# A change to a kernel

A Trainium2 kernel in Tile for eight cores. Each change is traced through the code before it is run; then its result is given, and at the end why.

## The inputs

From the reference program:

~~~python
kernel_name = 'mk_xattn_ffn_d1_seqx_r2_7ba9de'
~~~

The reference program's inputs, by name, type and shape, before any split over the cores:

~~~text
x: bfloat16 [2, 2048, 512]
ctx_1024: bfloat16 [2, 128, 512]
L0_xattn_Wq: bfloat16 [512, 512]
L0_xattn_Wk: bfloat16 [512, 512]
L0_xattn_Wv: bfloat16 [512, 512]
L0_xattn_Wcq: bfloat16 [512, 512]
L0_xattn_Wck: bfloat16 [512, 512]
L0_xattn_Wcv: bfloat16 [512, 512]
L0_xattn_gamma: bfloat16 [512]
L0_xattn_beta: bfloat16 [512]
L0_xattn_W1: bfloat16 [512, 512]
L0_xattn_b1: bfloat16 [512]
L0_ffn_wg: bfloat16 [32, 512]
L0_ffn_w1: bfloat16 [32, 512, 512]
L0_ffn_w2: bfloat16 [32, 512, 512]
L0_ffn_w3: bfloat16 [32, 512, 512]
L0_ffn_sw1: bfloat16 [512, 512]
L0_ffn_sw2: bfloat16 [512, 512]
L0_ffn_sw3: bfloat16 [512, 512]
~~~

## The kernel

This version passes the check below. Parts that the changes do not touch are left out, as marked.

~~~python
import numpy as np
import ml_dtypes
from concourse import bass, mybir
BF = mybir.dt.bfloat16
F32 = mybir.dt.float32
I32 = mybir.dt.int32
U32 = mybir.dt.uint32
ALU = mybir.AluOpType
ACTF = mybir.ActivationFunctionType
AX = mybir.AxisListType
GROUPS = [list(range(8))]
CHIP = ("core_a", "core_b", "hbm")
CAP = 640
NTOK = 4096
SCALE = 1.0 / float(np.sqrt(512.0))
def input_shard_spec():
    return {
        "x": ("core_a", None, None),
        "ctx_1024": ("core_a", None, None),
        "L0_ffn_w1": (CHIP, None, None),
        "L0_ffn_w2": (CHIP, None, None),
        "L0_ffn_w3": (CHIP, None, None),
    }
def _consts():
    bf = ml_dtypes.bfloat16
    ident = np.eye(128, dtype=np.float32)
    U = np.triu(np.ones((128, 128), np.float32))
# ... lines 28 to 33 left out
    L = np.zeros((128, 128), np.float32)
# ... lines 35 to 53 left out
def kernel(tc, ins, outs):
# ... lines 55 to 57 left out
    W = {k[3:] if k.startswith("L0_") else k: v for k, v in ins.items()}
# ... lines 59 to 64 left out
    agd = nc.dram_tensor("agd", [NTOK, 512], BF)
    gatd = nc.dram_tensor("gatd", [NTOK, 512], BF)
    ypd = nc.dram_tensor("ypd", [NTOK + CAP, 512], BF)
    PS = tc.psum_pool(name="psum", bufs=1)
    pers = tc.sbuf_pool(name="pers", bufs=1)
    with pers as pp, PS as ps:
        def psS():
            return ps.tile([128, 512], F32, name="psS", tag="S", bufs=4)
        def psT():
            return ps.tile([128, 512], BF, name="psT", tag="T", bufs=2)
        def psO():
            return ps.tile([128, 512], F32, name="psO", tag="O", bufs=2)
        pid = nc.sync.partition_id()
        c = pid % 4
        ident = pp.tile([128, 128], BF, name="ident")
        nc.scalar.dma_start(out=ident[:], in_=ident_d[:, :])
        eps5 = pp.tile([128, 1], F32, name="eps5")
        eps3 = pp.tile([128, 1], F32, name="eps3")
# ... lines 83 to 85 left out
        xnT = pp.tile([128, 4, 512], BF, name="xnT")
        base = pp.tile([128, 4, 512], F32, name="base")
        wsend = pp.tile([128, 8, 4, 4], BF, name="wsend")
        wown = pp.tile([128, 8, 4, 4], BF, name="wown")
        ones = pp.tile([128, 128], BF, name="ones")
        nc.vector.memset(ones[:], 1.0)
        def loadw(name, pool, eng=nc.sync, tag=None, bufs=1):
            t = pool.tile([128, 4, 512], BF, name=name, tag=tag or name, bufs=bufs)
            eng.dma_start(out=t[:], in_=W[name].rearrange("(k p) h -> p k h", p=128))
            return t
        fr_cm = tc.sbuf_pool(name="front", bufs=1)
        at_cm = tc.sbuf_pool(name="attn", bufs=1, side="right")
        fp = fr_cm.__enter__()
        ap = at_cm.__enter__()
        xv = x[0].rearrange("(g i p) d -> i p g d", i=4, p=128)
        xk = [(fp if i == 0 else ap).tile([128, 4, 512], BF, name=f"xk{i}") for i in range(4)]
        def loadx(i):
            src = xv[bass.ds((c + i) % 4, 1)].rearrange("o p g d -> (o p) g d")
            nc.sync.dma_start(out=xk[i][:], in_=src)
        wk = loadw("xattn_Wk", ap, eng=nc.scalar, tag="raw", bufs=3)
        loadx(0)
        wq = loadw("xattn_Wq", ap, eng=nc.scalar)
        loadx(1)
        loadx(2)
        loadx(3)
        mask = ap.tile([128, 512], BF, name="mask")
        nc.sync.dma_start(out=mask[:], in_=mask_d[bass.ds(c, 1), :, :].rearrange("o p k -> (o p) k"))
        ctxs = ap.tile([128, 512], BF, name="ctxs")
        nc.sync.dma_start(out=ctxs[:], in_=W["ctx_1024"][0])
        wv = loadw("xattn_Wv", fp)
        wck = loadw("xattn_Wck", ap, tag="raw", bufs=3)
        wcq = loadw("xattn_Wcq", ap, tag="raw", bufs=3)
        gbc = fp.tile([128, 512], BF, name="gbc")
        bbc = fp.tile([128, 512], BF, name="bbc")
        gv, bv = W["xattn_gamma"], W["xattn_beta"]
        gT = fp.tile([128, 4], BF, name="gT")
        bT = fp.tile([128, 4], BF, name="bT")
        nc.sync.dma_start(out=gT[:], in_=gv.rearrange("(k p) -> p k", p=128), allow_slow_non_contiguous=True)
        nc.sync.dma_start(out=bT[:], in_=bv.rearrange("(k p) -> p k", p=128), allow_slow_non_contiguous=True)
        nc.sync.dma_start(out=gbc[:], in_=gv.rearrange("(o d) -> o d", o=1).to_broadcast([128, 512]))
        nc.sync.dma_start(out=bbc[:], in_=bv.rearrange("(o d) -> o d", o=1).to_broadcast([128, 512]))
        wcv = loadw("xattn_Wcv", ap, tag="raw", bufs=3)
        w1 = loadw("xattn_W1", ap, tag="raw", bufs=3)
        b1row = fp.tile([1, 512], BF, name="b1row")
        nc.sync.dma_start(out=b1row[:], in_=W["xattn_b1"].rearrange("(o d) -> o d", o=1))
        wgs = fp.tile([32, 512], BF, name="wgs")
        nc.sync.dma_start(out=wgs[:], in_=W["ffn_wg"][:, :])
        Um = pp.tile([128, 128], BF, name="Um")
        nc.sync.dma_start(out=Um[:], in_=U_d[:, :])
        Lm = pp.tile([128, 128], BF, name="Lm")
        nc.sync.dma_start(out=Lm[:], in_=L_d[:, :])
        slt = pp.tile([128, 20], F32, name="slt")
        nc.sync.dma_start(out=slt[:], in_=sl_d[:, :])
        zt = pp.tile([128, 512], BF, name="zt")
        nc.vector.memset(zt[:], 0.0)
        def load_expert(e, pool):
            res = []
            for nm in ("ffn_w1", "ffn_w3", "ffn_w2"):
                t = pool.tile([128, 4, 512], BF, name=f"{nm}_{e}")
                nc.sync.dma_start(out=t[:], in_=W[nm][e].rearrange("(k p) h -> p k h", p=128))
                res.append(t)
            return res
        def stats(pool, src, mv=None, tagp=""):
            st = pool.tile([128, 6], F32, name="st", tag="st", bufs=8)
            nc.vector.bn_stats(st[:], src)
            if mv is None:
                mv = pool.tile([128, 2], F32, name="mv", tag="mv", bufs=8)[:]
            nc.vector.bn_aggr(mv, st[:])
            return mv
        def rstd_of(pool, var, eps, n=1):
            lnv = pool.tile([128, n], F32, name=f"lnv{n}", tag=f"lnv{n}", bufs=8)
            nc.scalar.activation(lnv[:], var, ACTF.Ln, bias=eps)
            rs = pool.tile([128, n], F32, name=f"rs{n}", tag=f"rs{n}", bufs=8)
            nc.scalar.activation(rs[:], lnv[:], ACTF.Exp, scale=-0.5)
            return rs
        def nbias(pool, mean, rs, n=1):
            nbt = pool.tile([128, n], F32, name=f"nbt{n}", tag=f"nbt{n}", bufs=8)
            nc.vector.scalar_tensor_tensor(nbt[:], mean, -1.0, rs[:], ALU.mult, ALU.mult)
            return nbt
        def ln_act(pool, dst, src, mv, rs):
            nbt = nbias(pool, mv[:, 0:1], rs)
            nc.scalar.activation(dst, src, ACTF.Identity, bias=nbt[:], scale=rs[:])
        def ev_act(o, i):
            nc.scalar.copy(o, i)
        def ev_dve(o, i):
            nc.vector.tensor_copy(o, i)
        def transpose4(src, dstT, ev):
            pt = psT()
            for k in range(4):
                nc.tensor.transpose(pt[:, k * 128:(k + 1) * 128], src[:, k * 128:(k + 1) * 128], ident[:])
            ev(dstT, pt[:].rearrange("p (k s) -> p k s", k=4))
        def transpose_w(src, dst, ev):
            for dchunk in range(4):
                pt = psT()
                for k in range(4):
                    nc.tensor.transpose(pt[:, k * 128:(k + 1) * 128], src[:, k, dchunk * 128:(dchunk + 1) * 128], ident[:])
                ev(dst[:, dchunk, :], pt[:])
        h = [(fp if i == 0 else ap).tile([128, 4, 512], BF, name=f"h{i}") for i in range(4)]
        hT = ap.tile([128, 4, 2048], BF, name="hT")
        def ln0(i):
            mv = ap.tile([128, 4, 2], F32, name="mv4", tag="mv4", bufs=4)
            for g in range(4):
                stats(ap, xk[i][:, g, :], mv[:, g, :])
            rs = rstd_of(ap, mv[:, :, 1], eps5[:], 4)
            nbt = nbias(ap, mv[:, :, 0], rs, 4)
            for g in range(4):
                o, src = h[i][:, g, :], xk[i][:, g, :]
                if i == 2:
                    nc.scalar.activation(o, src, ACTF.Identity, bias=nbt[:, g:g + 1], scale=rs[:, g:g + 1])
                else:
                    eng = nc.gpsimd if i == 3 else nc.vector
                    eng.tensor_scalar(o, src, mv[:, g, 0:1], rs[:, g:g + 1], ALU.subtract, ALU.mult)
                col = g * 512 + i * 128
                transpose4(o, hT[:, :, col:col + 128], ev_dve if i == 2 else ev_act)
        wkT = ap.tile([128, 4, 512], BF, name="wkT", tag="wT")
        transpose_w(wk, wkT, ev_act)
        ln0(0)
        def hown(k):
            return hT[:, k, :].rearrange("p (g r) -> p g r", g=4)[:, :, 0:128]
        QT = ap.tile([128, 4, 512], BF, name="QT")
        for dd in range(4):
            po = psO()
            for k in range(4):
                nc.tensor.matmul(po[:], wq[:, k, dd * 128:(dd + 1) * 128], hown(k), start=(k == 0), stop=(k == 3))
            ev_act(QT[:, dd, :], po[:])
        ln0(1)
        QpT = ap.tile([128, 4, 512], BF, name="QpT")
        for f in range(4):
            po = psO()
            for k in range(4):
                nc.tensor.matmul(po[:], wkT[:, k, f * 128:(f + 1) * 128], QT[:, k, :], start=(k == 0), stop=(k == 3))
            nc.scalar.activation(QpT[:, f, :], po[:], ACTF.Copy, scale=SCALE)
        ln0(2)
        ln0(3)
        def prep():
            ctxT = ap.tile([128, 4, 128], BF, name="ctxT")
            transpose4(ctxs, ctxT[:], ev_dve)
            wcqT = ap.tile([128, 4, 512], BF, name="wcqT", tag="wT")
            transpose_w(wcq, wcqT, ev_act)
            KcT = ap.tile([128, 4, 128], BF, name="KcT")
            po = psO()
            for dd in range(4):
                for k in range(4):
                    nc.tensor.matmul(po[:, dd * 128:(dd + 1) * 128], wck[:, k, dd * 128:(dd + 1) * 128], ctxT[:, k, :], start=(k == 0), stop=(k == 3))
            ev_act(KcT[:].rearrange("p a b -> p (a b)"), po[:])
            Mr = ap.tile([128, 4, 128], BF, name="Mr")
            Mg = fp.tile([128, 4, 128], BF, name="Mg")
            po = psO()
            for ee in range(4):
                for k in range(4):
                    nc.tensor.matmul(po[:, ee * 128:(ee + 1) * 128], wcqT[:, k, ee * 128:(ee + 1) * 128], KcT[:, k, :], start=(k == 0), stop=(k == 3))
            nc.scalar.activation(Mr[:].rearrange("p a b -> p (a b)"), po[:], ACTF.Copy, scale=SCALE)
            for k in range(4):
                nc.gpsimd.tensor_scalar(Mg[:, k, :], Mr[:, k, :], gT[:, k:k + 1], None, ALU.mult)
            po = psO()
            for k in range(4):
                nc.tensor.matmul(po[0:1, 0:128], bT[:, k:k + 1], Mr[:, k, :], start=(k == 0), stop=(k == 3))
            bM = fp.tile([1, 128], BF, name="bM")
            nc.scalar.copy(bM[:], po[0:1, 0:128])
            Vc = fp.tile([128, 512], BF, name="Vc")
            po = psO()
            for k in range(4):
                nc.tensor.matmul(po[:], ctxT[:, k, :], wcv[:, k, :], start=(k == 0), stop=(k == 3))
            nc.vector.tensor_tensor(Vc[:], po[:], bbc[:], ALU.add)
            w1g = fp.tile([128, 4, 512], BF, name="w1g")
            for k in range(4):
                nc.gpsimd.tensor_scalar(w1g[:, k, :], w1[:, k, :], gT[:, k:k + 1], None, ALU.mult)
            po = psO()
            for k in range(4):
                nc.tensor.matmul(po[0:1, :], bT[:, k:k + 1], w1[:, k, :], start=(k == 0), stop=(k == 3))
            b1p = fp.tile([1, 512], BF, name="b1p")
            nc.vector.tensor_tensor(b1p[:], po[0:1, :], b1row[:], ALU.add)
            dg = fp.tile([128, 4, 128], BF, name="dg")
            for k in range(4):
                nc.gpsimd.tensor_scalar(dg[:, k, :], ident[:], gT[:, k:k + 1], None, ALU.mult)
            wgT = fp.tile([128, 4, 32], BF, name="wgT")
            pt = psT()
            for k in range(4):
                nc.tensor.transpose(pt[:, k * 32:(k + 1) * 32], wgs[:, k * 128:(k + 1) * 128], ident[0:32, 0:32])
            nc.vector.tensor_copy(wgT[:].rearrange("p a b -> p (a b)"), pt[:, 0:128])
            return Mg, bM, Vc, w1g, b1p, dg, wgT
        agv = agd.ap().rearrange("(r t p) f -> t p r f", t=4, p=128)
        def attend(j):
            ng = j + 1
            Ss = []
            mx = ap.tile([128, 4], F32, name="mx", tag="mx", bufs=4)
            for g in range(ng):
                S = psS()
                for k in range(4):
                    nc.tensor.matmul(S[:], QpT[:, k, j * 128:(j + 1) * 128], hT[:, k, g * 512:(g + 1) * 512], start=(k == 0), stop=(k == 3 and g < j))
                if g == j:
                    nc.tensor.matmul(S[:], ident[:], mask[:], start=False, stop=True)
                nc.vector.reduce_max(mx[:, g:g + 1], S[:], axis=AX.X, negate=True)
                Ss.append(S)
            if ng > 1:
                nb = ap.tile([128, 1], F32, name="nb", tag="nb", bufs=4)
                nc.vector.tensor_reduce(nb[:], mx[:, 0:ng], axis=AX.X, op=ALU.min)
                nb = nb[:]
            else:
                nb = mx[:, 0:1]
            P = ap.tile([128, 2048], BF, name="P", tag="P", bufs=2)
            ls = ap.tile([128, 4], F32, name="ls", tag="ls", bufs=4)
            PT = ap.tile([128, 16, 128], BF, name="PT", tag="PT", bufs=2)
            for g in range(ng):
                nc.scalar.activation(P[:, g * 512:(g + 1) * 512], Ss[g][:], ACTF.Exp, bias=nb, accum_out=ls[:, g:g + 1])
                transpose4(P[:, g * 512:(g + 1) * 512], PT[:, g * 4:(g + 1) * 4, :], ev_dve)
            if ng > 1:
                l = fp.tile([128, 1], F32, name="l", tag="l", bufs=4)
                nc.vector.reduce_sum(l[:], ls[:, 0:ng], axis=AX.X)
                l = l[:]
            else:
                l = ls[:, 0:1]
            epl = fp.tile([128, 1], F32, name="epl", tag="epl", bufs=4)
            nc.vector.scalar_tensor_tensor(epl[:], l, 1e-3, l, ALU.mult, ALU.mult)
            dl = fp.tile([128, 128], BF, name="dl", tag="dl", bufs=4)
            nc.vector.tensor_scalar(dl[:], ident[:], l, None, ALU.mult)
            po = psO()
            nk = 4 * ng
            for dd in range(4):
                for kt in range(nk):
                    g, i = kt // 4, kt % 4
                    nc.tensor.matmul(po[:, dd * 128:(dd + 1) * 128], h[i][:, g, dd * 128:(dd + 1) * 128], PT[:, kt, :], start=(kt == 0), stop=(kt == nk - 1))
            oT = fp.tile([128, 4, 128], BF, name="oT", tag="oT", bufs=4)
            ev_act(oT[:].rearrange("p a b -> p (a b)"), po[:])
            return oT, epl, dl
        att = {}
        cross = []
        def chain(j, cc):
            psC = psO if j < 2 else psS
            oT, epl, dl = att[j]
            Mg, bM, Vc, w1g, b1p, dg, wgT = cross
            po = psC()
            for k in range(4):
                nc.tensor.matmul(po[:], oT[:, k, :], wv[:, k, :], start=(k == 0), stop=False)
            nc.tensor.matmul(po[:], dl[:], h[0][:, j, :], start=False, stop=True)
            mv = stats(fp, po[:])
            rs = rstd_of(fp, mv[:, 1:2], epl[:])
            xh = fp.tile([128, 512], BF, name="xh", tag="xh", bufs=4)
            ln_act(fp, xh[:], po[:], mv, rs)
            xhT = fp.tile([128, 4, 128], BF, name="xhT", tag="xhT", bufs=4)
            transpose4(xh, xhT[:], ev_act)
            yield
            sc = psC()
            for k in range(4):
                nc.tensor.matmul(sc[:, 0:128], xhT[:, k, :], Mg[:, k, :], start=(k == 0), stop=False)
            nc.tensor.matmul(sc[:, 0:128], ones[0:1, :], bM[:], start=False, stop=True)
            nb2 = fp.tile([128, 1], F32, name="nb2", tag="nb2", bufs=4)
            nc.vector.reduce_max(nb2[:], sc[:, 0:128], axis=AX.X, negate=True)
            pc = fp.tile([128, 128], BF, name="pc", tag="pc", bufs=4)
            l2 = fp.tile([128, 1], F32, name="l2", tag="l2", bufs=4)
            nc.scalar.activation(pc[:], sc[:, 0:128], ACTF.Exp, bias=nb2[:], accum_out=l2[:])
            nc.vector.reciprocal(l2[:], l2[:])
            nc.vector.tensor_scalar(pc[:], pc[:], l2[:], None, ALU.mult)
            pt = psT()
            nc.tensor.transpose(pt[:, 0:128], pc[:], ident[:])
            pcT = fp.tile([128, 128], BF, name="pcT", tag="pcT", bufs=4)
            ev_dve(pcT[:], pt[:, 0:128])
            yield
            pa = psC()
            nc.tensor.matmul(pa[:], pcT[:], Vc[:], start=True, stop=False)
            for k in range(4):
                nc.tensor.matmul(pa[:, k * 128:(k + 1) * 128], xhT[:, k, :], dg[:, k, :], start=False, stop=(k == 3))
            mv = stats(fp, pa[:])
            rs = rstd_of(fp, mv[:, 1:2], eps3[:])
            xh2 = fp.tile([128, 512], BF, name="xh2", tag="xh", bufs=4)
            ln_act(fp, xh2[:], pa[:], mv, rs)
            xh2T = fp.tile([128, 4, 128], BF, name="xh2T", tag="xhT", bufs=4)
            transpose4(xh2, xh2T[:], ev_act)
            h3 = fp.tile([128, 512], BF, name="h3r", tag="h3r", bufs=3)
            nc.gpsimd.tensor_tensor(h3[:], xh2[:], gbc[:], ALU.mult)
            nc.gpsimd.tensor_tensor(h3[:], h3[:], bbc[:], ALU.add)
            yield
            pf = psC()
            for k in range(4):
                nc.tensor.matmul(pf[:], xh2T[:, k, :], w1g[:, k, :], start=(k == 0), stop=False)
            nc.tensor.matmul(pf[:], ones[0:1, :], b1p[:], start=False, stop=True)
            fh = fp.tile([128, 512], F32, name="fh", tag="fh", bufs=2)
            nc.vector.scalar_tensor_tensor(fh[:], pf[:], 0.0, h3[:], ALU.max, ALU.add)
            mv = stats(fp, fh[:])
            rs = rstd_of(fp, mv[:, 1:2], eps3[:])
            xh3 = fp.tile([128, 512], BF, name="xh3", tag="xh3", bufs=4)
            ln_act(fp, xh3[:], fh[:], mv, rs)
            nc.gpsimd.tensor_tensor(xh3[:], xh3[:], gbc[:], ALU.mult)
            nc.gpsimd.tensor_tensor(xh3[:], xh3[:], bbc[:], ALU.add)
            nc.vector.scalar_tensor_tensor(base[:, j, :], xh3[:], 0.0, xk[0][:, j, :], ALU.max, ALU.add)
            yield
            mv = stats(fp, base[:, j, :])
            rs = rstd_of(fp, mv[:, 1:2], eps5[:])
            xn = fp.tile([128, 512], BF, name="xn", tag="xn", bufs=4)
            ln_act(fp, xn[:], base[:, j, :], mv, rs)
            cc.remote_dma_broadcast_einops(agv[j], xn[:], remote_sem=cc.sems[j], repeat="R p f -> S p R f")
            transpose4(xn, xnT[:, :, j * 128:(j + 1) * 128], ev_dve)
            yield
            lg = psC()
            for k in range(4):
                nc.tensor.matmul(lg[:, 0:32], xnT[:, k, j * 128:(j + 1) * 128], wgT[:, k, :], start=(k == 0), stop=(k == 3))
            lgs = lg[:, 0:32]
            gs = fp.tile([128, 8], F32, name="gs", tag="gs", bufs=2)
            nc.vector.tensor_reduce(gs[:], lgs.rearrange("p (g e) -> p g e", g=8), axis=AX.X, op=ALU.max)
            g8 = fp.tile([128, 8], F32, name="g8", tag="g8", bufs=2)
            nc.vector.max(g8[:], gs[:])
            nmx = fp.tile([128, 1], F32, name="nmx", tag="nmx", bufs=4)
            nc.vector.tensor_scalar(nmx[:], g8[:, 0:1], -1.0, None, ALU.mult)
            ex = fp.tile([128, 32], F32, name="ex", tag="ex", bufs=2)
            Z = fp.tile([128, 1], F32, name="Z", tag="Z", bufs=4)
            nc.scalar.activation(ex[:], lgs, ACTF.Exp, bias=nmx[:], accum_out=Z[:])
            pen = fp.tile([128, 8], F32, name="pen", tag="pen", bufs=2)
            nc.vector.tensor_scalar(pen[:], gs[:], g8[:, 3:4], -1e30, ALU.is_lt, ALU.mult)
            ml = fp.tile([128, 8, 4], F32, name="ml", tag="ml", bufs=2)
            nc.vector.tensor_tensor(ml[:], lgs.rearrange("p (g e) -> p g e", g=8), pen[:].unsqueeze(2).to_broadcast([128, 8, 4]), ALU.add)
            m8 = fp.tile([128, 8], F32, name="m8", tag="m8", bufs=2)
# ... lines 397 to 399 left out
            we = fp.tile([128, 32], F32, name="we", tag="we", bufs=2)
            ss = fp.tile([128, 1], F32, name="ss", tag="ss", bufs=4)
            nc.vector.scalar_tensor_tensor(we[:], mlf, m8[:, 3:4], ex[:], ALU.is_ge, ALU.mult, accum_out=ss[:])
            nc.vector.scalar_tensor_tensor(ss[:], Z[:], 1e-9, ss[:], ALU.mult, ALU.add)
            nc.vector.reciprocal(ss[:], ss[:])
            nc.vector.tensor_scalar(wsend[:, :, j, :], we[:].rearrange("p (g e) -> p g e", g=8), ss[:], None, ALU.mult)
            yield
        iotaA = pp.tile([128, 32, 128], BF, name="iotaA")
        iotaB = pp.tile([128, 20, 128], BF, name="iotaB")
        codeB = pp.tile([128, 32, 4], BF, name="codeB")
        np1 = pp.tile([128, 1], F32, name="np1")
        def iotas():
            nc.gpsimd.iota(iotaA[:], pattern=[[1, 32], [0, 128]], base=0, channel_multiplier=0, allow_small_or_imprecise_dtypes=True)
            nc.gpsimd.iota(iotaB[:], pattern=[[1, 20], [0, 128]], base=0, channel_multiplier=0, allow_small_or_imprecise_dtypes=True)
            nc.gpsimd.iota(codeB[:], pattern=[[1, 32], [0, 4]], base=0, channel_multiplier=0, allow_small_or_imprecise_dtypes=True)
            nc.gpsimd.iota(np1[:], pattern=[[0, 1]], base=1, channel_multiplier=1, allow_small_or_imprecise_dtypes=True)
        with tc.collective(replica_groups=GROUPS, shared_outs=[agd[:, :], wown[:]], sems=5) as cc:
            att[0] = attend(0)
            att[1] = attend(1)
            cross.extend(prep())
            iotas()
            gens = {}
            def step(j):
                if j not in gens:
                    gens[j] = chain(j, cc)
                next(gens[j])
            step(0)
            att[2] = attend(2)
            step(0)
            step(1)
            att[3] = attend(3)
            at_cm.__exit__(None, None, None)
            b1_cm = tc.sbuf_pool(name="back1", bufs=1, side="right", reuse_waits="tile")
            b1 = b1_cm.__enter__()
            xe = b1.tile([128, 20, 512], BF, name="xe")
            xw2 = load_w = None
            exw = [None] * 4
            b2_cm = None
            rest1 = {}
            b2_cm = tc.sbuf_pool(name="back2", bufs=1, side="right", reuse_waits="tile")
            ex2t = [[b1.tile([128, 4, 512], BF, name=f"ffn{n}_{e}") for n in (1, 3, 2)] for e in (2, 3)]
            b1b = dict(
                xeT=[b1.tile([128, 4, CAP], BF, name=f"xeT{n}") for n in range(2)],
                hE=[b1.tile([128, 4, CAP], BF, name=f"hE{n}") for n in range(2)],
            )
            sgt = [b1.tile([128, 512], BF, name=f"sg{n}") for n in range(3)]
            yot = [b1.tile([128, 512], BF, name=f"yo{n}") for n in range(6)]
            b2 = b2_cm.__enter__()
            sw1 = loadw("ffn_sw1", b2)
            sw3 = loadw("ffn_sw3", b2)
            sw2 = loadw("ffn_sw2", b2)
            exw[0] = load_expert(0, b2)
            ypf = ypd.ap()[0:NTOK, :].rearrange("(p a) d -> p a d", p=128)
            for z in range(4):
                nc.sync.dma_start(out=ypf[:, z * 8:(z + 1) * 8, :], in_=zt[:].unsqueeze(1).to_broadcast([128, 8, 512]))
            exw[1] = load_expert(1, b2)
            for e in (2, 3):
                exw[e] = ex2t[e - 2]
                for t, nm in zip(exw[e], ("ffn_w1", "ffn_w3", "ffn_w2")):
                    nc.sync.dma_start(out=t[:], in_=W[nm][e].rearrange("(k p) h -> p k h", p=128))
            for j in (0, 1, 2, 0, 1, 2, 3, 0, 1, 2, 3, 0, 1, 2, 3, 1, 2, 3, 2, 3, 3):
                step(j)
            cc.remote_dma_broadcast_einops(
                wown[:].rearrange("p r j e -> p r (j e)"), wsend[:].rearrange("p r j e -> p r (j e)"),
                remote_sem=cc.sems[4], rearrange="R p S f -> S p R f")
            cc.wait_inc(cc.sems[4], 16, acquire=[wown[:]])
            for j in range(4):
                cc.wait_inc(cc.sems[j], 16, acquire=[agd[:, :]])
        fr_cm.__exit__(None, None, None)
        rt_cm = tc.sbuf_pool(name="route", bufs=1, reuse_waits="tile")
        idr = pp.tile([128, 3, 20], F32, name="idr")
        idf = pp.tile([128, 20], F32, name="idf")
        emp = pp.tile([128, 20], F32, name="emp")
        wsl = pp.tile([128, 20], F32, name="wsl")
        gi = [pp.tile([128, 5], I32, name=f"gi{e}") for e in range(4)]
        si = [pp.tile([128, 5], I32, name=f"si{e}") for e in range(4)]
        with rt_cm as rp:
            M = rp.tile([128, 128], BF, name="M")
# ... lines 478 to 481 left out
            Cb = rp.tile([128, 128], BF, name="Cb")
# ... lines 483 to 486 left out
            pf_ = rp.tile([128, 128], F32, name="pf_")
            nc.vector.scalar_tensor_tensor(pf_[:], M[:], -8192.0, pps[:, 0:128], ALU.mult, ALU.add)
            pi = rp.tile([128, 128], I32, name="pi")
            nc.vector.tensor_scalar(pi[:], pf_[:], 8191.0, None, ALU.add)
            lo_i = rp.tile([128, 128], I32, name="lo_i")
            hi_i = rp.tile([128, 128], I32, name="hi_i")
            lo = rp.tile([128, 128], BF, name="lo")
            hi = rp.tile([128, 128], BF, name="hi")
            nc.vector.tensor_scalar(hi_i[:], pi[:], 5, None, ALU.arith_shift_right)
            nc.vector.tensor_copy(hi[:], hi_i[:])
            B0 = rp.tile([128, 20, 128], BF, name="B0")
            nc.vector.tensor_tensor(B0[:], iotaB[:], hi[:].unsqueeze(1).to_broadcast([128, 20, 128]), ALU.is_equal)
            B = rp.tile([128, 3, 20, 128], BF, name="B")
# ... lines 500 to 502 left out
            A = rp.tile([128, 32, 128], BF, name="A")
# ... lines 504 to 527 left out
        cnt = dict(sg=0, yo=0)
        def rot(lst, key):
            t = lst[cnt[key] % len(lst)]
            cnt[key] += 1
            return t
# ... lines 533 to 543 left out
        for t in range(4):
# ... lines 545 to 547 left out
            nc.vector.tensor_tensor(base[:, t, :], po[:], base[:, t, :], ALU.add)
        def expert(e):
            w1e, w3e, w2e = exw[e]
            xeT = b1b["xeT"][e % 2]
# ... lines 552 to 582 left out
        with tl_cm as tp:
            ev = [tp.tile([128, 8, 512], BF, name=f"ev{t}") for t in range(4)]
# ... lines 585 to 588 left out
            with gt_cm as gp:
                ga = [gp.tile([128, 8, 512], BF, name=f"ga{t}") for t in range(4)]
                ypv = ypd.ap()[0:NTOK, :].rearrange("(s t p) f -> t s p f", t=4, p=128)
                ov = out[:, :, :].rearrange("b (j c p) d -> j b p c d", j=4, c=4)
                with tc.collective(replica_groups=GROUPS, shared_outs=[t[:] for t in ev] + [t[:] for t in ga], sems=8) as cc:
# ... lines 594 to 597 left out
                    for t in range(4):
# ... lines 599 to 602 left out
                        fin = tp.tile([128, 512], BF, name="fin", tag="fin", bufs=4)
# ... lines 604 to 611 left out
~~~

## The check

Each version is built for the chip and then run in the instruction-level simulator with its race detector on. The run must end, and the outputs must be finite and agree with the reference within bounds. A version can fail by a data race, a semaphore race, a deadlock, NaN or inf, wrong values, a read of memory that it has not written, or a refusal by the build. The simulator fills memory that was never written with NaN and refuses most reads of bytes that still belong to an earlier tile. Tile gives a tile its slot at its first write; tiles of one tag take their slots in the order in which the code first writes them, while other ready work may be reordered; a deadlock over slots is found when the kernel is built. The race detector takes semaphore waits and drains, with what follows from them, as order. Queue order serves between TensorE's matmuls and transposes, except in the row-tile case below; on another engine it does not order a compute instruction's write after an earlier compute instruction's read, whatever the distance. It also counts as data races, when nothing orders them, two engines on one PSUM bank and 32-partition quadrant, reads included; two matmuls from different row tiles of one tiling mode into one bank and quadrant; and two Pool instructions in which different Q7 cores both read or both write the same 16 partitions, the cores being counted from each operand's start partition. A wait on an engine's compute instruction covers its earlier compute instructions. Most reads of SBUF or PSUM bytes last written under another tensor's name are refused, padding included.

## Change 1, to the kernel above

~~~diff
--- before.py
+++ after.py
@@ -104,8 +104,8 @@
             nc.sync.dma_start(out=xk[i][:], in_=src)
         wk = loadw("xattn_Wk", ap, eng=nc.scalar, tag="raw", bufs=3)
         loadx(0)
-        wq = loadw("xattn_Wq", ap, eng=nc.scalar)
         loadx(1)
+        wq = loadw("xattn_Wq", ap)
         loadx(2)
         loadx(3)
         mask = ap.tile([128, 512], BF, name="mask")
@@ -128,6 +128,8 @@
         w1 = loadw("xattn_W1", ap, tag="raw", bufs=3)
         b1row = fp.tile([1, 512], BF, name="b1row")
         nc.sync.dma_start(out=b1row[:], in_=W["xattn_b1"].rearrange("(o d) -> o d", o=1))
+        brow = fp.tile([1, 512], BF, name="brow")
+        nc.sync.dma_start(out=brow[:], in_=bv.rearrange("(o d) -> o d", o=1))
         wgs = fp.tile([32, 512], BF, name="wgs")
         nc.sync.dma_start(out=wgs[:], in_=W["ffn_wg"][:, :])
         Um = pp.tile([128, 128], BF, name="Um")
@@ -187,16 +189,11 @@
             for g in range(4):
                 stats(ap, xk[i][:, g, :], mv[:, g, :])
             rs = rstd_of(ap, mv[:, :, 1], eps5[:], 4)
-            nbt = nbias(ap, mv[:, :, 0], rs, 4)
             for g in range(4):
-                o, src = h[i][:, g, :], xk[i][:, g, :]
-                if i == 2:
-                    nc.scalar.activation(o, src, ACTF.Identity, bias=nbt[:, g:g + 1], scale=rs[:, g:g + 1])
-                else:
-                    eng = nc.gpsimd if i == 3 else nc.vector
-                    eng.tensor_scalar(o, src, mv[:, g, 0:1], rs[:, g:g + 1], ALU.subtract, ALU.mult)
+                o = h[i][:, g, :]
+                nc.vector.tensor_scalar(o, xk[i][:, g, :], mv[:, g, 0:1], rs[:, g:g + 1], ALU.subtract, ALU.mult)
                 col = g * 512 + i * 128
-                transpose4(o, hT[:, :, col:col + 128], ev_dve if i == 2 else ev_act)
+                transpose4(o, hT[:, :, col:col + 128], ev_act)
         wkT = ap.tile([128, 4, 512], BF, name="wkT", tag="wT")
         transpose_w(wk, wkT, ev_act)
         ln0(0)
@@ -229,41 +226,59 @@
                     nc.tensor.matmul(po[:, dd * 128:(dd + 1) * 128], wck[:, k, dd * 128:(dd + 1) * 128], ctxT[:, k, :], start=(k == 0), stop=(k == 3))
             ev_act(KcT[:].rearrange("p a b -> p (a b)"), po[:])
             Mr = ap.tile([128, 4, 128], BF, name="Mr")
-            Mg = fp.tile([128, 4, 128], BF, name="Mg")
+            Mg = ap.tile([128, 4, 128], BF, name="Mg")
             po = psO()
             for ee in range(4):
                 for k in range(4):
                     nc.tensor.matmul(po[:, ee * 128:(ee + 1) * 128], wcqT[:, k, ee * 128:(ee + 1) * 128], KcT[:, k, :], start=(k == 0), stop=(k == 3))
             nc.scalar.activation(Mr[:].rearrange("p a b -> p (a b)"), po[:], ACTF.Copy, scale=SCALE)
             for k in range(4):
-                nc.gpsimd.tensor_scalar(Mg[:, k, :], Mr[:, k, :], gT[:, k:k + 1], None, ALU.mult)
+                nc.vector.tensor_scalar(Mg[:, k, :], Mr[:, k, :], gT[:, k:k + 1], None, ALU.mult)
             po = psO()
             for k in range(4):
                 nc.tensor.matmul(po[0:1, 0:128], bT[:, k:k + 1], Mr[:, k, :], start=(k == 0), stop=(k == 3))
-            bM = fp.tile([1, 128], BF, name="bM")
+            bM = ap.tile([1, 128], BF, name="bM")
             nc.scalar.copy(bM[:], po[0:1, 0:128])
+            po = psO()
+            nc.tensor.matmul(po[:, 0:128], ones[0:1, :], bM[:], start=True, stop=True)
+            bMb = fp.tile([128, 128], F32, name="bMb")
+            nc.scalar.copy(bMb[:], po[:, 0:128])
+            Mgc = fp.tile([128, 4, 128], BF, name="Mgc")
+            po = psO()
+            for k in range(4):
+                nc.tensor.matmul(po[:, 0:128], ones[:], Mg[:, k, :], start=(k == 0), stop=(k == 3))
+            for k in range(4):
+                nc.vector.scalar_tensor_tensor(Mgc[:, k, :], po[:, 0:128], -1.0 / 512.0, Mg[:, k, :], ALU.mult, ALU.add)
             Vc = fp.tile([128, 512], BF, name="Vc")
             po = psO()
             for k in range(4):
                 nc.tensor.matmul(po[:], ctxT[:, k, :], wcv[:, k, :], start=(k == 0), stop=(k == 3))
             nc.vector.tensor_tensor(Vc[:], po[:], bbc[:], ALU.add)
-            w1g = fp.tile([128, 4, 512], BF, name="w1g")
-            for k in range(4):
-                nc.gpsimd.tensor_scalar(w1g[:, k, :], w1[:, k, :], gT[:, k:k + 1], None, ALU.mult)
+            Cg = fp.tile([128, 4, 512], BF, name="Cg")
+            for k in range(4):
+                nc.gpsimd.tensor_scalar(Cg[:, k, :], gbc[:], -1.0 / 512.0, None, ALU.mult)
+                kk = slice(k * 128, (k + 1) * 128)
+                nc.vector.scalar_tensor_tensor(Cg[:, k, kk], ident[:], gT[:, k:k + 1], Cg[:, k, kk], ALU.mult, ALU.add)
+            w1g = ap.tile([128, 4, 512], BF, name="w1g")
+            for k in range(4):
+                nc.vector.tensor_scalar(w1g[:, k, :], w1[:, k, :], gT[:, k:k + 1], None, ALU.mult)
+            po = psO()
+            for k in range(4):
+                nc.tensor.matmul(po[:], ones[:], w1g[:, k, :], start=(k == 0), stop=(k == 3))
+            w1c = fp.tile([128, 4, 512], BF, name="w1c")
+            for k in range(4):
+                nc.vector.scalar_tensor_tensor(w1c[:, k, :], po[:], -1.0 / 512.0, w1g[:, k, :], ALU.mult, ALU.add)
             po = psO()
             for k in range(4):
                 nc.tensor.matmul(po[0:1, :], bT[:, k:k + 1], w1[:, k, :], start=(k == 0), stop=(k == 3))
             b1p = fp.tile([1, 512], BF, name="b1p")
             nc.vector.tensor_tensor(b1p[:], po[0:1, :], b1row[:], ALU.add)
-            dg = fp.tile([128, 4, 128], BF, name="dg")
-            for k in range(4):
-                nc.gpsimd.tensor_scalar(dg[:, k, :], ident[:], gT[:, k:k + 1], None, ALU.mult)
             wgT = fp.tile([128, 4, 32], BF, name="wgT")
             pt = psT()
             for k in range(4):
                 nc.tensor.transpose(pt[:, k * 32:(k + 1) * 32], wgs[:, k * 128:(k + 1) * 128], ident[0:32, 0:32])
             nc.vector.tensor_copy(wgT[:].rearrange("p a b -> p (a b)"), pt[:, 0:128])
-            return Mg, bM, Vc, w1g, b1p, dg, wgT
+            return Mgc, bMb, Vc, Cg, w1c, b1p, wgT
         agv = agd.ap().rearrange("(r t p) f -> t p r f", t=4, p=128)
         def attend(j):
             ng = j + 1
@@ -277,6 +292,7 @@
                     nc.tensor.matmul(S[:], ident[:], mask[:], start=False, stop=True)
                 nc.vector.reduce_max(mx[:, g:g + 1], S[:], axis=AX.X, negate=True)
                 Ss.append(S)
+                yield
             if ng > 1:
                 nb = ap.tile([128, 1], F32, name="nb", tag="nb", bufs=4)
                 nc.vector.tensor_reduce(nb[:], mx[:, 0:ng], axis=AX.X, op=ALU.min)
@@ -289,6 +305,7 @@
             for g in range(ng):
                 nc.scalar.activation(P[:, g * 512:(g + 1) * 512], Ss[g][:], ACTF.Exp, bias=nb, accum_out=ls[:, g:g + 1])
                 transpose4(P[:, g * 512:(g + 1) * 512], PT[:, g * 4:(g + 1) * 4, :], ev_dve)
+                yield
             if ng > 1:
                 l = fp.tile([128, 1], F32, name="l", tag="l", bufs=4)
                 nc.vector.reduce_sum(l[:], ls[:, 0:ng], axis=AX.X)
@@ -299,7 +316,7 @@
             nc.vector.scalar_tensor_tensor(epl[:], l, 1e-3, l, ALU.mult, ALU.mult)
             dl = fp.tile([128, 128], BF, name="dl", tag="dl", bufs=4)
             nc.vector.tensor_scalar(dl[:], ident[:], l, None, ALU.mult)
-            po = psO()
+            po = psS()
             nk = 4 * ng
             for dd in range(4):
                 for kt in range(nk):
@@ -307,74 +324,107 @@
                     nc.tensor.matmul(po[:, dd * 128:(dd + 1) * 128], h[i][:, g, dd * 128:(dd + 1) * 128], PT[:, kt, :], start=(kt == 0), stop=(kt == nk - 1))
             oT = fp.tile([128, 4, 128], BF, name="oT", tag="oT", bufs=4)
             ev_act(oT[:].rearrange("p a b -> p (a b)"), po[:])
-            return oT, epl, dl
+            att[j] = (oT, epl, dl)
+            yield
         att = {}
         cross = []
         def chain(j, cc):
             psC = psO if j < 2 else psS
             oT, epl, dl = att[j]
-            Mg, bM, Vc, w1g, b1p, dg, wgT = cross
+            Mgc, bMb, Vc, Cg, w1c, b1p, wgT = cross
+            def small(name):
+                return fp.tile([128, 1], F32, name=name, tag=name, bufs=4)
+            pat = psC()
+            for d in range(4):
+                dd = slice(d * 128, (d + 1) * 128)
+                for k in range(4):
+                    nc.tensor.matmul(pat[:, dd], wv[:, k, dd], oT[:, k, :], start=(k == 0), stop=False)
+                nc.tensor.matmul(pat[:, dd], h[0][:, j, dd], dl[:], start=False, stop=True)
             po = psC()
             for k in range(4):
                 nc.tensor.matmul(po[:], oT[:, k, :], wv[:, k, :], start=(k == 0), stop=False)
             nc.tensor.matmul(po[:], dl[:], h[0][:, j, :], start=False, stop=True)
+            aT = fp.tile([128, 4, 128], BF, name="aT", tag="aT", bufs=4)
+            ev_act(aT[:].rearrange("p a b -> p (a b)"), pat[:])
             mv = stats(fp, po[:])
-            rs = rstd_of(fp, mv[:, 1:2], epl[:])
-            xh = fp.tile([128, 512], BF, name="xh", tag="xh", bufs=4)
-            ln_act(fp, xh[:], po[:], mv, rs)
-            xhT = fp.tile([128, 4, 128], BF, name="xhT", tag="xhT", bufs=4)
-            transpose4(xh, xhT[:], ev_act)
+            lv = small("lv")
+            nc.scalar.activation(lv[:], mv[:, 1:2], ACTF.Ln, bias=epl[:])
+            r1 = small("r1")
+            nc.scalar.activation(r1[:], lv[:], ACTF.Exp, scale=-0.5)
+            s1 = small("s1")
+            nc.scalar.activation(s1[:], lv[:], ACTF.Exp, scale=0.5)
+            ep2 = small("ep2")
+            nc.vector.scalar_tensor_tensor(ep2[:], s1[:], 1e-3, s1[:], ALU.mult, ALU.mult)
             yield
             sc = psC()
             for k in range(4):
-                nc.tensor.matmul(sc[:, 0:128], xhT[:, k, :], Mg[:, k, :], start=(k == 0), stop=False)
-            nc.tensor.matmul(sc[:, 0:128], ones[0:1, :], bM[:], start=False, stop=True)
-            nb2 = fp.tile([128, 1], F32, name="nb2", tag="nb2", bufs=4)
-            nc.vector.reduce_max(nb2[:], sc[:, 0:128], axis=AX.X, negate=True)
+                nc.tensor.matmul(sc[:, 0:128], aT[:, k, :], Mgc[:, k, :], start=(k == 0), stop=(k == 3))
+            sct = fp.tile([128, 128], F32, name="sct", tag="sct", bufs=4)
+            nc.vector.scalar_tensor_tensor(sct[:], sc[:, 0:128], r1[:], bMb[:], ALU.mult, ALU.add)
+            nb2 = small("nb2")
+            nc.vector.reduce_max(nb2[:], sct[:], axis=AX.X, negate=True)
             pc = fp.tile([128, 128], BF, name="pc", tag="pc", bufs=4)
-            l2 = fp.tile([128, 1], F32, name="l2", tag="l2", bufs=4)
-            nc.scalar.activation(pc[:], sc[:, 0:128], ACTF.Exp, bias=nb2[:], accum_out=l2[:])
+            l2 = small("l2")
+            nc.scalar.activation(pc[:], sct[:], ACTF.Exp, bias=nb2[:], accum_out=l2[:])
             nc.vector.reciprocal(l2[:], l2[:])
-            nc.vector.tensor_scalar(pc[:], pc[:], l2[:], None, ALU.mult)
+            nc.vector.tensor_scalar(pc[:], pc[:], l2[:], s1[:], ALU.mult, ALU.mult)
+            pbt = psC()
+            pb = psC()
+            for d in range(4):
+                dd = slice(d * 128, (d + 1) * 128)
+                for k in range(4):
+                    nc.tensor.matmul(pbt[:, dd], Cg[:, k, dd], aT[:, k, :], start=(k == 0 and d == 0), stop=False)
+            for k in range(4):
+                nc.tensor.matmul(pb[:], aT[:, k, :], Cg[:, k, :], start=(k == 0), stop=False)
             pt = psT()
             nc.tensor.transpose(pt[:, 0:128], pc[:], ident[:])
             pcT = fp.tile([128, 128], BF, name="pcT", tag="pcT", bufs=4)
             ev_dve(pcT[:], pt[:, 0:128])
             yield
-            pa = psC()
-            nc.tensor.matmul(pa[:], pcT[:], Vc[:], start=True, stop=False)
-            for k in range(4):
-                nc.tensor.matmul(pa[:, k * 128:(k + 1) * 128], xhT[:, k, :], dg[:, k, :], start=False, stop=(k == 3))
-            mv = stats(fp, pa[:])
-            rs = rstd_of(fp, mv[:, 1:2], eps3[:])
-            xh2 = fp.tile([128, 512], BF, name="xh2", tag="xh", bufs=4)
-            ln_act(fp, xh2[:], pa[:], mv, rs)
-            xh2T = fp.tile([128, 4, 128], BF, name="xh2T", tag="xhT", bufs=4)
-            transpose4(xh2, xh2T[:], ev_act)
-            h3 = fp.tile([128, 512], BF, name="h3r", tag="h3r", bufs=3)
-            nc.gpsimd.tensor_tensor(h3[:], xh2[:], gbc[:], ALU.mult)
-            nc.gpsimd.tensor_tensor(h3[:], h3[:], bbc[:], ALU.add)
+            nc.tensor.matmul(pb[:], pcT[:], Vc[:], start=False, stop=True)
+            for d in range(4):
+                dd = slice(d * 128, (d + 1) * 128)
+                nc.tensor.matmul(pbt[:, dd], Vc[:, dd], pcT[:], start=False, stop=(d == 3))
+            bTt = fp.tile([128, 4, 128], BF, name="bTt", tag="bTt", bufs=4)
+            mv = stats(fp, pb[:])
+            ev_act(bTt[:].rearrange("p a b -> p (a b)"), pbt[:])
+            lv = small("lv")
+            nc.scalar.activation(lv[:], mv[:, 1:2], ACTF.Ln, bias=ep2[:])
+            s2 = fp.tile([128, 1], BF, name="s2", tag="s2", bufs=4)
+            nc.scalar.activation(s2[:], lv[:], ACTF.Exp, scale=0.5)
+            ep3 = small("ep3")
+            nc.vector.scalar_tensor_tensor(ep3[:], s2[:], 1e-3, s2[:], ALU.mult, ALU.mult)
+            pt = psT()
+            nc.tensor.transpose(pt[0:1, 0:128], s2[:], ident[:])
+            s2r = fp.tile([1, 128], BF, name="s2r", tag="s2r", bufs=4)
+            ev_dve(s2r[:], pt[0:1, 0:128])
             yield
             pf = psC()
-            for k in range(4):
-                nc.tensor.matmul(pf[:], xh2T[:, k, :], w1g[:, k, :], start=(k == 0), stop=False)
-            nc.tensor.matmul(pf[:], ones[0:1, :], b1p[:], start=False, stop=True)
-            fh = fp.tile([128, 512], F32, name="fh", tag="fh", bufs=2)
-            nc.vector.scalar_tensor_tensor(fh[:], pf[:], 0.0, h3[:], ALU.max, ALU.add)
+            pg = psC()
+            for k in range(4):
+                nc.tensor.matmul(pf[:], bTt[:, k, :], w1c[:, k, :], start=(k == 0), stop=False)
+            nc.tensor.matmul(pf[:], s2r[:], b1p[:], start=False, stop=True)
+            for k in range(4):
+                nc.tensor.matmul(pg[:], bTt[:, k, :], Cg[:, k, :], start=(k == 0), stop=False)
+            nc.tensor.matmul(pg[:], s2r[:], brow[:], start=False, stop=True)
+            fr = fp.tile([128, 512], BF, name="fr", tag="fr", bufs=3)
+            nc.scalar.activation(fr[:], pf[:], ACTF.Relu)
+            fh = fp.tile([128, 512], F32, name="fh", tag="fh", bufs=3)
+            nc.vector.tensor_tensor(fh[:], pg[:], fr[:], ALU.add)
             mv = stats(fp, fh[:])
-            rs = rstd_of(fp, mv[:, 1:2], eps3[:])
-            xh3 = fp.tile([128, 512], BF, name="xh3", tag="xh3", bufs=4)
-            ln_act(fp, xh3[:], fh[:], mv, rs)
-            nc.gpsimd.tensor_tensor(xh3[:], xh3[:], gbc[:], ALU.mult)
-            nc.gpsimd.tensor_tensor(xh3[:], xh3[:], bbc[:], ALU.add)
-            nc.vector.scalar_tensor_tensor(base[:, j, :], xh3[:], 0.0, xk[0][:, j, :], ALU.max, ALU.add)
-            yield
+            rs = rstd_of(fp, mv[:, 1:2], ep3[:])
+            yield
+            t1 = fp.tile([128, 512], BF, name="t1", tag="t1", bufs=3)
+            nc.vector.scalar_tensor_tensor(t1[:], fh[:], mv[:, 0:1], gbc[:], ALU.subtract, ALU.mult)
+            nc.vector.scalar_tensor_tensor(t1[:], t1[:], rs[:], bbc[:], ALU.mult, ALU.add)
+            nc.vector.scalar_tensor_tensor(base[:, j, :], t1[:], 0.0, xk[0][:, j, :], ALU.max, ALU.add)
             mv = stats(fp, base[:, j, :])
             rs = rstd_of(fp, mv[:, 1:2], eps5[:])
             xn = fp.tile([128, 512], BF, name="xn", tag="xn", bufs=4)
-            ln_act(fp, xn[:], base[:, j, :], mv, rs)
+            nc.vector.tensor_scalar(xn[:], base[:, j, :], mv[:, 0:1], rs[:], ALU.subtract, ALU.mult)
+            yield
             cc.remote_dma_broadcast_einops(agv[j], xn[:], remote_sem=cc.sems[j], repeat="R p f -> S p R f")
-            transpose4(xn, xnT[:, :, j * 128:(j + 1) * 128], ev_dve)
+            transpose4(xn, xnT[:, :, j * 128:(j + 1) * 128], ev_act)
             yield
             lg = psC()
             for k in range(4):
@@ -414,20 +464,36 @@
             nc.gpsimd.iota(codeB[:], pattern=[[1, 32], [0, 4]], base=0, channel_multiplier=0, allow_small_or_imprecise_dtypes=True)
             nc.gpsimd.iota(np1[:], pattern=[[0, 1]], base=1, channel_multiplier=1, allow_small_or_imprecise_dtypes=True)
         with tc.collective(replica_groups=GROUPS, shared_outs=[agd[:, :], wown[:]], sems=5) as cc:
-            att[0] = attend(0)
-            att[1] = attend(1)
             cross.extend(prep())
-            iotas()
             gens = {}
-            def step(j):
+            agen = {j: attend(j) for j in range(4)}
+            def step(j, n=1):
                 if j not in gens:
                     gens[j] = chain(j, cc)
-                next(gens[j])
+                for _ in range(n):
+                    next(gens[j])
+            def astep(j, n=1):
+                for _ in range(n):
+                    next(agen[j])
+            astep(0, 3)
+            astep(1, 5)
+            astep(2, 3)
             step(0)
-            att[2] = attend(2)
+            astep(2, 3)
             step(0)
             step(1)
-            att[3] = attend(3)
+            astep(2, 1)
+            astep(3, 1)
+            step(0)
+            step(1)
+            astep(3, 3)
+            step(0)
+            step(1)
+            astep(3, 4)
+            iotas()
+            step(0)
+            step(1)
+            astep(3, 1)
             at_cm.__exit__(None, None, None)
             b1_cm = tc.sbuf_pool(name="back1", bufs=1, side="right", reuse_waits="tile")
             b1 = b1_cm.__enter__()
@@ -457,8 +523,12 @@
                 exw[e] = ex2t[e - 2]
                 for t, nm in zip(exw[e], ("ffn_w1", "ffn_w3", "ffn_w2")):
                     nc.sync.dma_start(out=t[:], in_=W[nm][e].rearrange("(k p) h -> p k h", p=128))
-            for j in (0, 1, 2, 0, 1, 2, 3, 0, 1, 2, 3, 0, 1, 2, 3, 1, 2, 3, 2, 3, 3):
-                step(j)
+            for j in (2, 3, 2, 3, 0, 2, 3, 1, 2, 3, 0, 1, 2, 3, 0, 1, 2, 3, 1, 2, 3):
+                for _ in [0]:
+                    try:
+                        step(j)
+                    except StopIteration:
+                        pass
             cc.remote_dma_broadcast_einops(
                 wown[:].rearrange("p r j e -> p r (j e)"), wsend[:].rearrange("p r j e -> p r (j e)"),
                 remote_sem=cc.sems[4], rearrange="R p S f -> S p R f")
~~~

### Trace

1. Hunks in order.
   - `wq` moves to the sync queue, after `loadx(1)`.
   - `brow` [1,512] is new in `fp`.
   - `ln0` runs all four i on VectorE and evacuates by ScalarE; `nbt` goes.
   - `prep`: `Mg`, `bM`, `w1g` move to `ap`; `bMb`, `Mgc`, `Cg`, `w1c` are new in `fp`; `dg` goes.
   - `attend` becomes a generator, and its output bank comes from `psS` (tag S, 4 slots).
   - `chain` becomes seven steps on unnormalised data. New tiles: `aT`, `sct`, `bTt`, `s2`, `s2r`, `fr`, `t1` and several [128,1] tiles. PSUM pairs are `pat`/`po`, `pbt`/`pb`, `pf`/`pg`.
   - The driver has `astep`, a new order, later `iotas()`, and a loop that catches StopIteration.

2. Loads. Do the sync-queue loads wait on each other in a cycle? Tag raw has 3 slots: wk, wck, wcq, then wcv (needs one of them free) and w1 (needs another free). wk frees after `transpose_w(wk, ...)`. wck frees after the KcT matmuls, which need `ctxs`, loaded earlier. `b1row` and `brow` stand behind w1, and nothing before w1's slot needs them. `brow` is written by its DMA before `pg` reads it. No cycle.

3. `ln0`. `mv[:, g, 0:1]` and `rs[:, g:g + 1]` are two fp32 pointer scalars, so they share one dtype as VectorE needs. `nbt` had no other reader.

4. `prep`. `bM` is copied out, then broadcast by `ones[0:1, :]`, K=1, to 128 rows: legal. `ones[:]` times `Mg[:, k, :]`, summed over k, puts the column sum on every row, so `Mgc` is Mg minus its column mean; `w1c` likewise. Each of these VectorE ops takes one PSUM tensor and one SBUF tensor. `gT` is a bf16 pointer scalar now read by VectorE; the Trainium skill states that VectorE converts a [P,1] scalar at its own dtype. `Cg`: Pool writes -g/512 in slice k, then VectorE adds diag(g) in place at the same addresses. Tile tracks that dependency and supplies the wait.

5. Lifetime. `at_cm.__exit__` follows the last `astep(3,1)`. Does a chain read anything in `ap` afterwards? It reads `wv`, `h[0]`, `xk[0]`, `Mgc`, `bMb`, `Vc`, `Cg`, `w1c`, `b1p`, `wgT`, `brow`, `gbc`, `bbc` and the `oT`, `epl`, `dl` of `att[j]`, all in `fp`, and `ident`, `eps5`, `base`, `xnT` in `pp`. `Mg`, `bM`, `w1g` are read in `prep` only.

6. Generator counts. attend(j) yields 2(j+1)+1: 3, 5, 7, 9. The driver gives 3; 5; 3+3+1=7; 1+3+4+1=9. Each `att[j]` is stored before its last yield and before step(j). chain has 7 yields. Before the loop, j=0 gets 5 and j=1 gets 4. The loop adds 3, 4, 7, 7, totals 8, 8, 7, 7. The eighth call for 0 and 1 raises StopIteration, which is caught. All chains reach the `wsend` write.

7. Tag O, 2 slots. After chain 0's second step, `pbt` and `pb` hold both. Next in tag order are chain 1's `pat`, `po`. Do they deadlock? The slots free after chain 0's third step, which needs `pcT` (tag T) and `Vc` and no new O tile, so that work is ready and may go ahead. Chain 1's `sc`, `pbt`, `pb` follow its `pat`, `po`; then chain 0's `pf`, `pg` wait for chain 1's third step, again with no new O tile. T order there: chain 0's pc and s2, chain 1's pc, chain 1's s2; none needs a later O tile. No cycle.

8. Tag S, 4 slots. attend(2)'s three S tiles end in Exp before its `po`; attend(3)'s four S tiles come after that and are freed before its own `po`. Chains 2 and 3: `pat`,`po`,`pat`,`po`, then chain 2 `sc`,`pbt`,`pb`, chain 3 `sc`,`pbt`,`pb`. Chain 2 keeps two; chain 3's `sc` and `pbt` take two; its `pb` takes `sc`'s slot once `sct` is made. Closed. Total banks 4+2+2=8.

9. Accumulation bits. `pat` uses start per d, but group d ends before d+1 starts. `pbt` uses `start=(k == 0 and d == 0)`: that matmul clears the whole bank's bits, so d=1, k=0 finds them clear and overwrites, then k=1..3 add. The later `Vc` matmuls add, as the bits stay set. Could d=1 go before d=0? All sixteen have the same inputs ready, and d=0, k=0 is the first write that gives the slot, with the earliest place in code. No reason for a swap appears. Stop on d=3 only: the Trainium skill says last_mm has no observable effect on hardware.

10. Banks across engines. `pb` goes to VectorE stats and `pbt` to ScalarE: separate banks. `pf` to ScalarE and `pg` to VectorE: separate tiles too.

11. Algebra. aT·Mgc·r1 + bMb is the old score. `pc` is multiplied by 1/l2 and s1, and `pb` = s1 times old `pa`, since aT·Cg=(a−mean)g. `ep2`=1e-3·s1² keeps the eps ratio. `bTt`, uncentred, meets centred `w1c` and `Cg`; `s2r` scales `b1p` and `brow`, so `fh` is s2 times the old one, with `ep3`=1e-3·s2². ReLU commutes with positive s2. `t1` then gives (fh−mean)·g·rs+b. Shapes: `pbt[:, dd]` = Vc[:,dd].T·pcT, [d, tok], right. bf16 Cg rounds 511/512 to 1, a fifth of a percent on the diagonal entry; small.

12. Is `s2` transposable? [128,1] bf16 into `pt[0:1,0:128]`, same dtype, even count: legal. The K=1 `s2r` matmul starts at partition 0.

13. Rotations: `fh`, `t1`, `fr` with 3 slots serve at most two chains between steps 4 and 5; `s1`, `aT`, `xn` have four slots for four chains. `lv` is used twice per chain, each within its step.

14. Space. In the late phase `fp` sums to 68,032 B (from 59,072). The printed `pp` tiles are 29,408, back1 is 74,752 and back2 36,864: 209,056 against about 212,800. Printed tiles fit by about 3,750 B; lines 83 to 85 and 397 to 399 are left out. The earlier phase is 29,408+68,032+97,792=195,232.

15. `iotas()` moves later, still before its first printed reader in the route section. The broadcasts keep one increment of `cc.sems[j]` per chain.

16. Weighing: no fault found. The riskiest access is `pbt`'s single-start accumulation, closed by `start=(k == 0 and d == 0)` clearing the whole bank. Remaining doubts are the margin of about 3,750 B and routing sensitivity to bf16. The forecast is a pass.

Verdict before the run: it passes the check (chance of passing: 78 in 100).

### Result

The version passed the check.

## Why change 1 passed

A near version read memory that it had not written, or went out of bounds:

~~~text
concourse.bass_interp.WorkerFailure: Worker process crashed during simulation: 3 (exit code 1), 6 (exit code 1)
Worker 3 raised RuntimeError: Attempt to read data for sbuf tensor wsend_111 (id: 11) accessed memory that's partially uninitialized
(The other workers' errors are in this exception's `raised`, and on stderr.)
~~~

From that version to this one:

~~~diff
--- before.py
+++ after.py
@@ -524,5 +524,5 @@
                 for t, nm in zip(exw[e], ("ffn_w1", "ffn_w3", "ffn_w2")):
                     nc.sync.dma_start(out=t[:], in_=W[nm][e].rearrange("(k p) h -> p k h", p=128))
-            for j in (2, 3, 2, 3, 0, 2, 3, 1, 2, 3, 0, 2, 3, 1, 2, 3, 2, 3):
+            for j in (2, 3, 2, 3, 0, 2, 3, 1, 2, 3, 0, 1, 2, 3, 0, 1, 2, 3, 1, 2, 3):
                 for _ in [0]:
                     try:
~~~

The place that could break most easily is the hand-written step count. Each `chain` now has seven yields, and the write `wsend[:, :, j, :]` stands before the last. Ahead of the loop, chain 0 is stepped 5 times and chain 1 four times.

In the near version's tuple, 0 and 1 each occur twice, and 2 and 3 seven times each. Chain 0 reaches seven. Chain 1 stops at six, with its `agv[1]` broadcast issued but `wsend[:, :, 1, :]` never written. The next broadcast reads the whole of `wsend`, and the message names it: "sbuf tensor wsend_111 ... partially uninitialized". Its `try` could not reveal the shortage, since too few calls raise nothing.

The passing tuple holds 0 three times, 1 four times, and 2 and 3 seven times each: totals 8, 8, 7, 7. Every slice is written, and the eighth calls end in the caught `StopIteration`. The deciding rule comes from the code (a generator's code up to a yield runs only when it is stepped that far) and from the message (most reads of bytes never written are refused, as this one was).

The rest also holds. The SBUF tiles that the chains read after `at_cm.__exit__` lie in `fp` or `pp`, and `start=(k == 0 and d == 0)` clears the `pbt` bank's bits once.

On a chip. No chip run of this version is shown, and a pass in the simulator leaves that open.

The trace in hindsight. The forecast was right. Step 6 decided it: seven yields, 5 and 4 steps ahead of the loop, then 3, 4, 7, 7, totals 8, 8, 7, 7; the recount agrees. Step 14 recounts to the byte: 209,056 in the late phase, 8,960 of growth in `fp`.

Step 9's "No reason for a swap appears" is a guess about the scheduler. Step 11's 511/512 is the entry for a gamma of 1, and gamma's values are not shown; the value of `eps3` is left out. Steps 14 and 15 leave unseen tiles and readers open. Step 15's "one increment" is loosely put: each chain issues one broadcast, and each of the eight senders adds 2 to a receiver's `cc.sems[j]`, 16 in all.

The pass settles the space margin and the slot order, and, for the simulator, the `pbt` accumulation and the routing's tolerance to bf16.

To carry over. When a change adds or moves yields in generators stepped by a hand-written order, count each generator's steps, before and inside the loop, against its yields and check that the one holding the last write is reached. A caught `StopIteration` hides a surplus, and a shortage raises nothing there.
